# A change to a kernel

A Trainium2 kernel in Tile. Each change is traced through the code before it is run; then its result is given, and at the end why.

## The inputs

The reference program's inputs, by name, type and shape:

~~~text
x: float32 [2, 1024, 256]
cond_2048: float32 [2, 512]
itok_S_0_1023: int32 [1024]
cond_1024: float32 [2, 256]
mask_BxSx1_fk1: float32 [2, 1024, 1]
mask_BxS_ff1: float32 [2, 1024]
L0_cond_ln_w: float32 [256]
L0_cond_ln_b: float32 [256]
L0_cond_Wq: float32 [256, 256]
L0_cond_bq: float32 [256]
L0_cond_Wk: float32 [256, 256]
L0_cond_bk: float32 [256]
L0_cond_Wv: float32 [256, 256]
L0_cond_bv: float32 [256]
L0_cond_W_emb: float32 [512, 512]
L0_cond_b_emb: float32 [512]
L0_cond_ln2_w: float32 [256]
L0_cond_ln2_b: float32 [256]
L0_cond_W_out: float32 [256, 256]
L0_cond_b_out: float32 [256]
L1_cond_W_ada: float32 [512, 768]
L1_cond_b_ada: float32 [768]
L1_cond_gamma: float32 [256]
L1_cond_beta: float32 [256]
L1_cond_W_in: float32 [256, 1024]
L1_cond_conv_w: float32 [512, 1, 4]
L1_cond_conv_b: float32 [512]
L1_cond_W_xp: float32 [512, 96]
L1_cond_W_dt: float32 [64, 512]
L1_cond_b_dt: float32 [512]
L1_cond_A_log: float32 [512, 16]
L1_cond_D_param: float32 [512]
L1_cond_W_out: float32 [512, 256]
L2_cond_norm1_g: float32 [256]
L2_cond_norm1_b: float32 [256]
L2_cond_norm2_g: float32 [256]
L2_cond_norm2_b: float32 [256]
L2_cond_Wx: float32 [512, 256]
L2_cond_bx: float32 [512]
L2_cond_Wz: float32 [512, 256]
L2_cond_bz: float32 [512]
L2_cond_Wf: float32 [256, 512]
L2_cond_bf: float32 [256]
L2_cond_Wada: float32 [768, 512]
L2_cond_bada: float32 [768]
L2_cond_Wc1: float32 [512, 512]
L2_cond_bc1: float32 [512]
L2_cond_Wc2: float32 [512, 512]
L2_cond_bc2: float32 [512]
L2_cond_Wdbc1: float32 [96, 512]
L2_cond_Wdt1: float32 [512, 64]
L2_cond_bdt1: float32 [512]
L2_cond_Alog1: float32 [512, 16]
L2_cond_Dp1: float32 [512]
L2_cond_Wdbc2: float32 [96, 512]
L2_cond_Wdt2: float32 [512, 64]
L2_cond_bdt2: float32 [512]
L2_cond_Alog2: float32 [512, 16]
L2_cond_Dp2: float32 [512]
L3_cond_norm_w: float32 [256]
L3_cond_norm_b: float32 [256]
L3_cond_q_w: float32 [256, 256]
L3_cond_q_b: float32 [256]
L3_cond_k_w: float32 [256, 256]
L3_cond_k_b: float32 [256]
L3_cond_v_w: float32 [256, 256]
L3_cond_v_b: float32 [256]
L3_cond_emb_w: float32 [512, 512]
L3_cond_emb_b: float32 [512]
L3_cond_sb_norm_w: float32 [256]
L3_cond_sb_norm_b: float32 [256]
L3_cond_out_w: float32 [256, 256]
L3_cond_out_b: float32 [256]
~~~

## The kernel

This version passes the check below.

~~~python
from contextlib import ExitStack
import numpy as np
import concourse.bass as bass
import concourse.tile as tile
from concourse import mybir
from concourse._compat import with_exitstack
from concourse.masks import make_identity
F32 = mybir.dt.float32
I32 = mybir.dt.int32
AF = mybir.ActivationFunctionType
ALU = mybir.AluOpType
AX = mybir.AxisListType
PSUM = bass.MemoryType.PSUM
DRAM = bass.MemoryType.DRAM
P = 128
B, T, D = 2, 1024, 256
NB = T // P
E = 512
NM = E // P
NS = 16
R = 64
TH = 512
HD0 = 32
NG = 4
HD3 = 16
EPS = 1e-5
def _vec(v):
    return np.asarray(v).reshape(-1, P).T
def _mat(w):
    w = np.asarray(w)
    return w.reshape(-1, P, w.shape[1]).transpose(1, 0, 2)
def _per_channel(w):
    w = np.asarray(w).reshape(E, -1)
    return w.reshape(NM, P, -1).transpose(1, 0, 2).reshape(P, -1)
def _flat(*parts):
    return np.concatenate([np.asarray(p).reshape(P, -1) for p in parts], axis=1)
def _tall(w):
    w = np.asarray(w)
    return np.concatenate([w, np.zeros((P - w.shape[0], w.shape[1]), w.dtype)], axis=0)
def _interleave_bc(w):
    w = np.asarray(w)
    bc = w[:, R:].reshape(w.shape[0], 2, NS).transpose(0, 2, 1).reshape(w.shape[0], 2 * NS)
    return np.concatenate([w[:, :R], bc], axis=1)
def _pad_heads(w, at=None):
    w = np.asarray(w)
    w = w.reshape(-1, D // HD3, HD3)
    out = np.zeros((w.shape[0], D // HD3, 32), w.dtype)
    out[:, :, :HD3] = w
    if at is not None:
        out[:, :, HD3 + at] = 1.0
    return out.reshape(w.shape[0], -1)
def _columns(a):
    parts = {
        "ln_w": _vec(a["L0_cond_ln_w"]),
        "ln_b": _vec(a["L0_cond_ln_b"]),
        "bk": _vec(a["L0_cond_bk"]),
        "b_emb": _vec(a["L0_cond_b_emb"]),
        "ln2_w": _vec(a["L0_cond_ln2_w"]),
        "ln2_b": _vec(a["L0_cond_ln2_b"]),
        "b_ada1": _vec(a["L1_cond_b_ada"]),
        "gamma": _vec(a["L1_cond_gamma"]),
        "beta": _vec(a["L1_cond_beta"]),
        "conv_w": _per_channel(a["L1_cond_conv_w"]),
        "conv_b": _vec(a["L1_cond_conv_b"]),
        "bdt_0": _vec(a["L1_cond_b_dt"]),
        "D_0": _vec(a["L1_cond_D_param"]),
        "bz": _vec(a["L2_cond_bz"]),
        "bx": _vec(a["L2_cond_bx"]),
        "norm2_g": _vec(a["L2_cond_norm2_g"]),
        "norm2_b": _vec(a["L2_cond_norm2_b"]),
        "bc1": _vec(a["L2_cond_bc1"]),
        "bc2": _vec(a["L2_cond_bc2"]),
        "bdt_1": _vec(a["L2_cond_bdt1"]),
        "bdt_2": _vec(a["L2_cond_bdt2"]),
        "D_1": _vec(a["L2_cond_Dp1"]),
        "D_2": _vec(a["L2_cond_Dp2"]),
        "norm_w": _vec(a["L3_cond_norm_w"]),
        "norm_b": _vec(a["L3_cond_norm_b"]),
        "q_b": _vec(_pad_heads(np.asarray(a["L3_cond_q_b"])[None], 1)),
        "k_b": _vec(_pad_heads(np.asarray(a["L3_cond_k_b"])[None], 0)),
        "emb_b": _vec(a["L3_cond_emb_b"]),
        "sb_w": _vec(a["L3_cond_sb_norm_w"]),
        "sb_b": _vec(a["L3_cond_sb_norm_b"]),
        "A_0": _per_channel(a["L1_cond_A_log"]),
        "A_1": _per_channel(a["L2_cond_Alog1"]),
        "A_2": _per_channel(a["L2_cond_Alog2"]),
    }
    offs, n = {}, 0
    for k, v in parts.items():
        offs[k] = n
        n += v.shape[1]
    return offs, np.concatenate(list(parts.values()), axis=1)
def _layout(a):
    offs, cols = _columns(a)
    cond = np.asarray(a["cond_2048"])
    masks = [
        np.asarray(a["mask_BxSx1_fk1"]).reshape(B, T),
        np.asarray(a["mask_BxS_ff1"]).reshape(B, T),
    ]
    g = lambda name: np.asarray(a[name])
    arrays = {
        "x": g("x"),
        "idx": g("itok_S_0_1023").reshape(NB, P).T,
        "cond": cond.reshape(B, E // P, P).transpose(2, 1, 0),
        "cols": cols,
        "mask_rows": np.stack(masks),
        "mask_cols": np.concatenate([m.reshape(B * NB, P).T for m in masks], axis=1),
        "rows": np.concatenate(
            [
                g("L0_cond_bq"), g("L0_cond_bv"), g("L0_cond_b_out"),
                g("L1_cond_b_ada")[2 * D :],
                g("L2_cond_norm1_g"), g("L2_cond_norm1_b"), g("L2_cond_bada"), g("L2_cond_bf"),
                g("L3_cond_v_b"), g("L3_cond_out_b"),
            ]
        ),
        "w0": _flat(*(_mat(a[f"L0_cond_{n}"]) for n in ("Wq", "Wk", "Wv", "W_out"))),
        "w1a": _flat(_mat(a["L1_cond_W_in"])),
        "w1b": _flat(
            _mat(_interleave_bc(a["L1_cond_W_xp"])), _tall(a["L1_cond_W_dt"]), _mat(a["L1_cond_W_out"])
        ),
        "w2a": _flat(_mat(g("L2_cond_Wz").T), _mat(g("L2_cond_Wx").T)),
        "w2b": _flat(_mat(g("L2_cond_Wc1").T)),
        "w2c": _flat(_mat(g("L2_cond_Wc2").T)),
        "w2d": _flat(
            _mat(_interleave_bc(g("L2_cond_Wdbc1").T)), _mat(_interleave_bc(g("L2_cond_Wdbc2").T)),
            _tall(g("L2_cond_Wdt1").T), _tall(g("L2_cond_Wdt2").T), _mat(g("L2_cond_Wf").T),
        ),
        "w3a": _flat(_mat(_pad_heads(a["L3_cond_q_w"])), _mat(_pad_heads(a["L3_cond_k_w"]))),
        "w3b": _flat(_mat(a["L3_cond_v_w"]), _mat(a["L3_cond_out_w"])),
        "we0": _flat(_mat(a["L0_cond_W_emb"])),
        "we1": _flat(_mat(a["L1_cond_W_ada"])),
        "we2": _flat(_mat(g("L2_cond_Wada").T)),
        "we3": _flat(_mat(a["L3_cond_emb_w"])),
    }
    return offs, {k: np.ascontiguousarray(v) for k, v in arrays.items()}
@with_exitstack
def blocks_kernel(ctx: ExitStack, tc: tile.TileContext, d: dict, out: bass.AP, offs: dict):
    nc = tc.nc
    keep = ctx.enter_context(tc.tile_pool(name="keep", bufs=1))
    small = ctx.enter_context(tc.tile_pool(name="small", bufs=2))
    dram = ctx.enter_context(tc.tile_pool(name="scratch", bufs=2, space=DRAM))
    x_sb = keep.tile([P, B * NB, D], F32, name="x_sb")
    for b in range(B):
        for h in range(2):
            k0 = b * NB + h * (NB // 2)
            nc.sync.dma_start(
                x_sb[:, k0 : k0 + NB // 2, :],
                d["x"][b, h * TH : (h + 1) * TH, :].rearrange("(k p) d -> p k d", p=P),
            )
    cols = keep.tile([P, d["cols"].shape[1]], F32, name="cols")
    nc.scalar.dma_start(cols, d["cols"])
    cond = keep.tile([P, E // P, B], F32, name="cond")
    nc.scalar.dma_start(cond, d["cond"])
    mcols = keep.tile([P, 2 * B * NB], F32, name="mcols")
    nc.scalar.dma_start(mcols, d["mask_cols"])
    idx = keep.tile([P, NB], I32, name="idx")
    nc.scalar.dma_start(idx, d["idx"])
    ident = keep.tile([P, P], F32, name="ident")
    make_identity(nc, ident)
    def col(name, i=0, n=1):
        return cols[:, offs[name] + i : offs[name] + i + n]
    def load(name, tag, queue=None):
        t = wpool.tile([P, d[name].shape[1]], F32, name=name, tag=tag, bufs=4 if tag == "w8" else 1)
        (queue or nc.sync).dma_start(t, d[name])
        return t
    def bias_rows(pool, at, n, name):
        t = pool.tile([P, n * D], F32, name=name, bufs=1)
        nc.scalar.dma_start(t, d["rows"][at * D : (at + n) * D].partition_broadcast(P))
        return t
    def view(t, at, kb, n):
        return t[:, at : at + kb * n].rearrange("p (k n) -> p k n", n=n)
    a_neg = keep.tile([P, 3, NM, NS], F32, name="a_neg")
    a_flat = a_neg.rearrange("p a m n -> p (a m n)")
    nc.scalar.activation(a_flat, col("A_0", 0, 3 * NM * NS), AF.Exp)
    nc.vector.tensor_scalar(a_flat, a_flat, -1.0, None, ALU.mult)
    def layernorm(dst, src, nb):
        mv = small.tile([P, nb, 2], F32, name="mv")
        for k in range(nb):
            st = small.tile([P, 6], F32, name="st", bufs=4)
            nc.vector.bn_stats(st, src[:, k, :])
            nc.vector.bn_aggr(mv[:, k, :], st)
        rstd = small.tile([P, nb], F32, name="rstd")
        nc.vector.tensor_scalar(rstd, mv[:, :, 1], EPS, None, ALU.add)
        nc.scalar.activation(rstd, rstd, AF.Sqrt)
        nc.vector.reciprocal(rstd, rstd)
        for k in range(nb):
            nc.vector.tensor_scalar(
                dst[:, k, :], src[:, k, :], mv[:, k, 0:1], rstd[:, k : k + 1], ALU.subtract, ALU.mult
            )
    def to_features(src, evac):
        for kb in range(2):
            for h in range(2):
                ps = mm.tile([P, TH], F32, name="ps")
                for i in range(4):
                    nc.tensor.transpose(
                        ps[:, i * P : (i + 1) * P], src[:, h * 4 + i, kb * P : (kb + 1) * P], ident
                    )
                evac(kb, h, ps)
    def half(h):
        return slice(h * TH, (h + 1) * TH)
    def affine(dst, w, b):
        def evac(kb, h, ps):
            nc.scalar.activation(dst[:, kb, half(h)], ps, AF.Identity, bias=b(kb), scale=w(kb))
        return evac
    def linear_f(w, m0, nm, src, kbs, evac, rows=P):
        for m in range(nm):
            for h in range(2):
                ps = mm.tile([P, TH], F32, name="ps")
                for kb in range(kbs):
                    nc.tensor.matmul(
                        ps[:rows, :],
                        lhsT=w[:, kb, m0 + m * rows : m0 + (m + 1) * rows],
                        rhs=src[:, kb, half(h)],
                        start=kb == 0,
                        stop=kb == kbs - 1,
                    )
                evac(m, h, ps[:rows, :])
    def linear_t(w, src, kbs, evac):
        for k in range(0, NB, 2):
            ps = mm.tile([P, TH], F32, name="ps")
            for j in range(2):
                for kb in range(kbs):
                    nc.tensor.matmul(
                        ps[:, j * D : (j + 1) * D],
                        lhsT=src[:, kb, (k + j) * P : (k + j + 1) * P],
                        rhs=w[:, kb, :],
                        start=kb == 0,
                        stop=kb == kbs - 1,
                    )
            evac(k, ps.rearrange("p (j n) -> p j n", j=2))
    def over(row, n):
        return row.unsqueeze(1).to_broadcast([P, n, D])
    def add_residual(b, bias):
        def evac(k, ps):
            t = work.tile([P, 2, D], F32, name="res", bufs=3)
            nc.vector.tensor_tensor(t, ps, over(bias, 2), ALU.add)
            xs = x_sb[:, b * NB + k : b * NB + k + 2, :]
            nc.gpsimd.tensor_tensor(xs, xs, t, ALU.add)
        return evac
    def add_gated(b, gate, src_of):
        def evac(k, ps):
            t = work.tile([P, 2, D], F32, name="res", bufs=3)
            nc.vector.tensor_tensor(t, src_of(k, ps), over(gate, 2), ALU.mult)
            xs = x_sb[:, b * NB + k : b * NB + k + 2, :]
            nc.gpsimd.tensor_tensor(xs, xs, t, ALU.add)
        return evac
    sc = keep.tile([P, E // P, B], F32, name="sc")
    nc.scalar.activation(sc, cond, AF.Silu)
    mods = {
        n: (keep.tile([P, 2, B], F32, name=f"mod_w{n}"), keep.tile([P, 2, B], F32, name=f"mod_b{n}"))
        for n in (0, 1, 3)
    }
    gate1 = keep.tile([P, B, D], F32, name="gate1")
    gate2 = keep.tile([P, B, D], F32, name="gate2")
    w1m = keep.tile([P, B, D], F32, name="w1m")
    b1m = keep.tile([P, B, D], F32, name="b1m")
    def conditioning(pool):
        scb = pool.tile([P, E // P, B, P], F32, name="scb")
        nc.vector.tensor_copy(scb, sc.unsqueeze(3).to_broadcast([P, E // P, B, P]))
        we = {}
        for n in (0, 1, 2, 3):
            t = pool.tile([P, d[f"we{n}"].shape[1]], F32, name=f"we{n}")
            nc.sync.dma_start(t, d[f"we{n}"])
            we[n] = t.rearrange("p (k n) -> p k n", k=E // P)
        r1 = bias_rows(pool, 3, 1, "r1")
        r2 = bias_rows(pool, 4, 5, "r2")
        def as_columns(n, bias, scale_at, shift_at, w, b):
            ps = mm.tile([P, TH], F32, name="ps")
            for m in range(4):
                for kb in range(E // P):
                    nc.tensor.matmul(
                        ps[:, m * B : (m + 1) * B],
                        lhsT=we[n][:, kb, m * P : (m + 1) * P],
                        rhs=sc[:, kb, :],
                        start=kb == 0,
                        stop=kb == E // P - 1,
                    )
            e = small.tile([P, 4, B], F32, name="e")
            nc.vector.tensor_tensor(
                e,
                ps[:, : 4 * B].rearrange("p (m b) -> p m b", b=B),
                col(bias, 0, 4).unsqueeze(2).to_broadcast([P, 4, B]),
                ALU.add,
            )
            scale, shift = e[:, scale_at : scale_at + 2, :], e[:, shift_at : shift_at + 2, :]
            wm, bm = mods[n]
            cb = lambda name: col(name, 0, 2).unsqueeze(2).to_broadcast([P, 2, B])
            nc.vector.scalar_tensor_tensor(wm, scale, 1.0, cb(w), ALU.add, ALU.mult)
            nc.vector.scalar_tensor_tensor(bm, scale, 1.0, cb(b), ALU.add, ALU.mult)
            nc.vector.tensor_tensor(bm, bm, shift, ALU.add)
        def as_rows(n, b, at, width):
            ps = mm.tile([P, TH], F32, name="ps")
            for kb in range(E // P):
                nc.tensor.matmul(
                    ps[:, :width],
                    lhsT=scb[:, kb, b, :],
                    rhs=we[n][:, kb, at : at + width],
                    start=kb == 0,
                    stop=kb == E // P - 1,
                )
            return ps[:, :width]
        as_columns(0, "b_emb", 0, 2, "ln2_w", "ln2_b")
        as_columns(1, "b_ada1", 2, 0, "gamma", "beta")
        as_columns(3, "emb_b", 0, 2, "sb_w", "sb_b")
        for b in range(B):
            nc.vector.tensor_tensor(gate1[:, b, :], as_rows(1, b, 2 * D, D), r1, ALU.add)
            nc.vector.tensor_tensor(gate2[:, b, :], as_rows(2, b, 2 * D, D), r2[:, 4 * D :], ALU.add)
            ss = pool.tile([P, 2, D], F32, name="ss")
            nc.vector.tensor_tensor(
                ss.rearrange("p a d -> p (a d)"), as_rows(2, b, 0, 2 * D), r2[:, 2 * D : 4 * D], ALU.add
            )
            nc.vector.scalar_tensor_tensor(
                w1m[:, b, :], ss[:, 1, :], 1.0, r2[:, 0:D], ALU.add, ALU.mult
            )
            nc.vector.scalar_tensor_tensor(
                b1m[:, b, :], ss[:, 1, :], 1.0, r2[:, D : 2 * D], ALU.add, ALU.mult
            )
            nc.vector.tensor_tensor(b1m[:, b, :], b1m[:, b, :], ss[:, 0, :], ALU.add)
    def modulated_out(b, y, n, w, bias):
        layernorm(y, y, NB)
        wm, bm = mods[n]
        hT = work.tile([P, 2, T], F32, name="hT", tag="t8")
        def evac(kb, h, ps):
            nc.scalar.activation(
                hT[:, kb, half(h)], ps, AF.Silu, bias=bm[:, kb, b : b + 1], scale=wm[:, kb, b : b + 1]
            )
        to_features(y, evac)
        linear_t(w, hT, 2, add_residual(b, bias))
    def layer0(b):
        xb = x_sb[:, b * NB : (b + 1) * NB, :]
        t8 = lambda name, shape: work.tile(shape, F32, name=name, tag="t8")
        xn = t8("xn", [P, NB, D])
        layernorm(xn, xb, NB)
        xT = t8("xT", [P, 2, T])
        to_features(xn, affine(xT, lambda kb: col("ln_w", kb), lambda kb: col("ln_b", kb)))
        mrow = work.tile([P, T], F32, name="mrow", bufs=2)
        nc.scalar.dma_start(mrow, d["mask_rows"][0, b, :].partition_broadcast(P))
        nc.gpsimd.tensor_scalar(mrow, mrow, -1.0, 1.0, ALU.mult, ALU.add)
        nc.gpsimd.tensor_scalar(mrow, mrow, -1e6, None, ALU.mult)
        kT = t8("kT", [P, 2, T])
        def evac_k(m, h, ps):
            nc.vector.scalar_tensor_tensor(
                kT[:, m, half(h)], ps, col("bk", m), mrow[:, half(h)], ALU.add, ALU.add
            )
        linear_f(wk, 0, 2, xT, 2, evac_k)
        ksum = small.tile([P, 2], F32, name="ksum")
        for m in range(2):
            kmax = small.tile([P, 1], F32, name="kmax")
            nc.vector.tensor_reduce(kmax, kT[:, m, :], AX.X, ALU.max, negate=True)
            nc.scalar.activation(
                kT[:, m, :], kT[:, m, :], AF.Exp, bias=kmax, accum_out=ksum[:, m : m + 1]
            )
        nc.vector.reciprocal(ksum, ksum)
        k = t8("k", [P, NB, D])
        for t in range(0, NB, 2):
            ps = mm.tile([P, TH], F32, name="ps")
            for j in range(2):
                for m in range(2):
                    at = j * D + m * P
                    nc.tensor.transpose(
                        ps[:, at : at + P], kT[:, m, (t + j) * P : (t + j + 1) * P], ident
                    )
            nc.scalar.copy(k[:, t : t + 2, :], ps.rearrange("p (j n) -> p j n", j=2))
        v = t8("v", [P, NB, D])
        def evac_v(t, ps):
            nc.vector.tensor_tensor(v[:, t : t + 2, :], ps, over(bv, 2), ALU.add)
            for j in range(2):
                c = b * NB + t + j
                nc.vector.tensor_scalar(
                    v[:, t + j, :], v[:, t + j, :], mcols[:, c : c + 1], None, ALU.mult
                )
        linear_t(wv, xT, 2, evac_v)
        q = t8("q", [P, NB, D])
        linear_t(
            wq, xT, 2,
            lambda t, ps: nc.vector.tensor_tensor(q[:, t : t + 2, :], ps, over(bq, 2), ALU.add),
        )
        nh = NB * D // HD0
        qh = q.rearrange("p k (h e) -> p (k h) e", e=HD0)
        qmax = small.tile([P, nh], F32, name="qmax")
        nc.vector.tensor_reduce(qmax, qh, AX.X, ALU.max)
        nc.vector.tensor_tensor(qh, qh, qmax.unsqueeze(2).to_broadcast([P, nh, HD0]), ALU.subtract)
        nc.scalar.activation(q, q, AF.Exp)
        qsum = small.tile([P, nh], F32, name="qsum")
        nc.vector.tensor_reduce(qsum, qh, AX.X, ALU.add)
        nc.vector.reciprocal(qsum, qsum)
        nc.gpsimd.tensor_tensor(qh, qh, qsum.unsqueeze(2).to_broadcast([P, nh, HD0]), ALU.mult)
        qT = t8("qT", [P, 2, T])
        to_features(q, lambda kb, h, ps: nc.scalar.copy(qT[:, kb, half(h)], ps))
        att = work.tile([P, 2, P], F32, name="att", bufs=2)
        nc.vector.memset(att, 0.0)
        for m in range(2):
            ps = mm.tile([P, TH], F32, name="ps")
            for t in range(NB):
                nc.tensor.matmul(
                    ps[:, :P],
                    lhsT=k[:, t, m * P : (m + 1) * P],
                    rhs=v[:, t, m * P : (m + 1) * P],
                    start=t == 0,
                    stop=t == NB - 1,
                )
            for j in range(P // HD0):
                s = slice(j * HD0, (j + 1) * HD0)
                nc.vector.tensor_scalar(att[s, m, s], ps[s, s], ksum[s, m : m + 1], None, ALU.mult)
        y = t8("y", [P, NB, D])
        for t in range(0, NB, 2):
            ps = mm.tile([P, TH], F32, name="ps")
            for j in range(2):
                for m in range(2):
                    at = j * D + m * P
                    nc.tensor.matmul(
                        ps[:, at : at + P],
                        lhsT=qT[:, m, (t + j) * P : (t + j + 1) * P],
                        rhs=att[:, m, :],
                        start=True,
                        stop=True,
                    )
            nc.scalar.copy(y[:, t : t + 2, :], ps.rearrange("p (j n) -> p j n", j=2))
        modulated_out(b, y, 0, wo, bo)
    def ssm(n, u, w_dbc, w_dt, finish):
        dbc = work.tile([R + 2 * NS, T], F32, name="dbc", bufs=1)
        linear_f(
            w_dbc, 0, 1, u, NM,
            lambda m, h, ps: nc.scalar.copy(dbc[:, half(h)], ps),
            rows=R + 2 * NS,
        )
        bc_d = dram.tile([2 * NS, T], F32, name="bc_d")
        nc.sync.dma_start(bc_d, dbc[R:, :])
        dt = work.tile([P, NM, T], F32, name="dt", tag="big")
        dtu = work.tile([P, NM, T], F32, name="dtu", tag="big")
        for pair in range(0, NM, 2):
            ex = work.tile([P, 2, T], F32, name="ex", tag="t8")
            for i in range(2):
                m = pair + i
                for h in range(2):
                    ps = mm.tile([P, TH], F32, name="ps")
                    nc.tensor.matmul(
                        ps, lhsT=w_dt[:R, m * P : (m + 1) * P], rhs=dbc[:R, half(h)], start=True, stop=True
                    )
                    nc.scalar.activation(ex[:, i, half(h)], ps, AF.Abs, bias=col(f"bdt_{n}", m))
                    nc.vector.tensor_scalar(
                        dt[:, m, half(h)], ps, col(f"bdt_{n}", m), 0.0, ALU.add, ALU.max
                    )
            lg = dtu[:, pair : pair + 2, :]
            nc.scalar.activation(ex, ex, AF.Exp, scale=-1.0)
            nc.scalar.activation(lg, ex, AF.Ln, bias=1.0)
            for i in range(2):
                m = pair + i
                lost = work.tile([P, T], F32, name="lost", tag="t4")
                nc.vector.tensor_scalar(lost, ex[:, i, :], 1.0, 1.0, ALU.add, ALU.subtract)
                nc.gpsimd.tensor_tensor(lost, ex[:, i, :], lost, ALU.subtract)
                nc.gpsimd.tensor_tensor(lost, lg[:, i, :], lost, ALU.add)
                nc.vector.tensor_tensor(dt[:, m, :], dt[:, m, :], lost, ALU.add)
                nc.gpsimd.tensor_tensor(dtu[:, m, :], dt[:, m, :], u[:, m, :], ALU.mult)
        last = small.tile([P, NS, NM], F32, name="last")
        for h in range(2):
            ys = [accp.tile([P, TH], F32, name="acc") for _ in range(NM)]
            for s in range(NS):
                if s % 2 == 0:
                    bc = work.tile([P, 4, TH], F32, name="bc", bufs=2)
                    nc.sync.dma_start(bc, bc_d[2 * s : 2 * s + 4, half(h)].partition_broadcast(P))
                for m in range(NM):
                    da = work.tile([P, TH], F32, name="da", bufs=3)
                    nc.scalar.activation(
                        da, dt[:, m, half(h)], AF.Exp, scale=a_neg[:, n, m, s : s + 1]
                    )
                    st = work.tile([P, TH], F32, name="state", bufs=4)
                    nc.gpsimd.tensor_tensor(st, dtu[:, m, half(h)], bc[:, 2 * (s % 2), :], ALU.mult)
                    nc.vector.tensor_tensor_scan(
                        st, da, st, 0.0 if h == 0 else last[:, s, m : m + 1], ALU.mult, ALU.add
                    )
                    if h == 0:
                        nc.scalar.copy(last[:, s, m : m + 1], st[:, TH - 1 : TH])
                    nc.vector.tensor_tensor(st, st, bc[:, 2 * (s % 2) + 1, :], ALU.mult)
                    nc.tensor.matmul(ys[m], lhsT=ident, rhs=st, start=s == 0, stop=s == NS - 1)
            for m in range(NM):
                finish(m, h, ys[m])
    def layer1(b, xd):
        xg = work.tile([P, NB, D], F32, name="xg", tag="t8")
        for k in range(NB):
            gather(xg[:, k, :], xd, k)
        layernorm(xg, xg, NB)
        hT = work.tile([P, 2, T], F32, name="hT", tag="t8")
        wm, bm = mods[1]
        to_features(
            xg, affine(hT, lambda kb: wm[:, kb, b : b + 1], lambda kb: bm[:, kb, b : b + 1])
        )
        w_in = view(w1a, 0, 2, 2 * E)
        xm = work.tile([P, NM, T], F32, name="xm", tag="big")
        sz = work.tile([P, NM, T], F32, name="sz", tag="big")
        raw = {}
        def evac_x(m, h, ps):
            if h == 0:
                raw[m] = work.tile([P, 3 + T], F32, name="raw", tag="t4")
                nc.vector.memset(raw[m][:, :3], 0.0)
            nc.scalar.copy(raw[m][:, 3 + h * TH : 3 + (h + 1) * TH], ps)
            if h == 0:
                return
            cw = lambda k: col("conv_w", 4 * m + k)
            acc = work.tile([P, T], F32, name="conv", tag="t4")
            nc.vector.tensor_scalar(acc, raw[m][:, 3:], cw(3), col("conv_b", m), ALU.mult, ALU.add)
            for k in range(3):
                nc.vector.scalar_tensor_tensor(
                    acc, raw[m][:, k : k + T], cw(k), acc, ALU.mult, ALU.add
                )
            nc.scalar.activation(xm[:, m, :], acc, AF.Silu)
        linear_f(w_in, 0, NM, hT, 2, evac_x)
        linear_f(
            w_in, E, NM, hT, 2,
            lambda m, h, ps: nc.scalar.activation(sz[:, m, half(h)], ps, AF.Silu),
        )
        nx = NM * (R + 2 * NS)
        def finish(m, h, ps):
            o = xm[:, m, half(h)]
            nc.vector.scalar_tensor_tensor(o, o, col("D_0", m), ps, ALU.mult, ALU.add)
            nc.vector.tensor_tensor(o, o, sz[:, m, half(h)], ALU.mult)
        ssm(0, xm, view(w1b, 0, NM, R + 2 * NS), w1b[:, nx : nx + E], finish)
        y = work.tile([P, NB, D], F32, name="y1", tag="t8")
        yd = dram.tile([T, D], F32, name="yd")
        def evac_y(k, ps):
            nc.scalar.copy(y[:, k : k + 2, :], ps)
        linear_t(view(w1b, nx + E, NM, D), xm, NM, evac_y)
        nc.sync.dma_start(yd.rearrange("(k p) d -> p k d", p=P), y)
        yg = work.tile([P, NB, D], F32, name="yg", tag="t8")
        for k in range(NB):
            gather(yg[:, k, :], yd, k)
        evac = add_gated(b, gate1[:, b, :], lambda k, _: yg[:, k : k + 2, :])
        for k in range(0, NB, 2):
            evac(k, None)
    def gather(dst, src, k):
        nc.gpsimd.indirect_dma_start(
            out=dst,
            out_offset=None,
            in_=src,
            in_offset=bass.IndirectOffsetOnAxis(ap=idx[:, k : k + 1], axis=0),
            bounds_check=T - 1,
            oob_is_err=False,
        )
    def layer2(b):
        xb = x_sb[:, b * NB : (b + 1) * NB, :]
        skip = work.tile([P, NB, D], F32, name="skip", tag="t8")
        layernorm(skip, xb, NB)
        nc.gpsimd.tensor_tensor(skip, skip, over(w1m[:, b, :], NB), ALU.mult)
        nc.vector.tensor_tensor(skip, skip, over(b1m[:, b, :], NB), ALU.add)
        evac = add_gated(b, gate2[:, b, :], lambda _, t: t)
        for k in range(0, NB, 2):
            t = work.tile([P, 2, D], F32, name="sb", tag="res", bufs=3)
            nc.gpsimd.tensor_tensor(t, skip[:, k : k + 2, :], over(bf, 2), ALU.add)
            evac(k, t)
        layernorm(skip, skip, NB)
        xT = work.tile([P, 2, T], F32, name="xT", tag="t8")
        to_features(skip, affine(xT, lambda kb: col("norm2_g", kb), lambda kb: col("norm2_b", kb)))
        mz = work.tile([P, NM, T], F32, name="mz", tag="big")
        linear_f(
            view(w2a, 0, 2, E), 0, NM, xT, 2,
            lambda m, h, ps: nc.vector.tensor_scalar(
                mz[:, m, half(h)], ps, col("bz", m), None, ALU.add
            ),
        )
        z1 = work.tile([P, NM, T], F32, name="z1", tag="big")
        z2 = work.tile([P, NM, T], F32, name="z2", tag="big")
        linear_f(
            view(w2b, 0, NM, E), 0, NM, mz, NM,
            lambda m, h, ps: nc.scalar.activation(
                z1[:, m, half(h)], ps, AF.Identity, bias=col("bc1", m)
            ),
        )
        linear_f(
            view(w2c, 0, NM, E), 0, NM, mz, NM,
            lambda m, h, ps: nc.vector.tensor_scalar(
                z2[:, m, half(1 - h)][:, ::-1], ps, col("bc2", m), None, ALU.add
            ),
        )
        nx, at = NM * (R + 2 * NS), 2 * NM * (R + 2 * NS)
        def finish_of(z, n):
            def finish(m, h, ps):
                o = z[:, m, half(h)]
                nc.vector.scalar_tensor_tensor(o, o, col(f"D_{n}", m), ps, ALU.mult, ALU.add)
            return finish
        ssm(1, z1, view(w2d, 0, NM, R + 2 * NS), w2d[:, at : at + E], finish_of(z1, 1))
        ssm(2, z2, view(w2d, nx, NM, R + 2 * NS), w2d[:, at + E : at + 2 * E], finish_of(z2, 2))
        def evac_x(m, h, ps):
            act = work.tile([P, TH], F32, name="act", tag="da", bufs=3)
            nc.scalar.activation(act, ps, AF.Silu, bias=col("bx", m))
            o = z1[:, m, half(h)]
            nc.vector.tensor_tensor(o, o, z2[:, m, half(1 - h)][:, ::-1], ALU.add)
            nc.gpsimd.tensor_tensor(o, o, act, ALU.mult)
        linear_f(view(w2a, 2 * E, 2, E), 0, NM, xT, 2, evac_x)
        linear_t(
            view(w2d, at + 2 * E, NM, D), z1, NM, add_gated(b, gate2[:, b, :], lambda _, ps: ps)
        )
    def attention_inputs(b):
        xb = x_sb[:, b * NB : (b + 1) * NB, :]
        xn = work.tile([P, NB, D], F32, name="xn", tag="t8")
        layernorm(xn, xb, NB)
        xT = work.tile([P, 2, T], F32, name="xT", tag="t8")
        to_features(xn, affine(xT, lambda kb: col("norm_w", kb), lambda kb: col("norm_b", kb)))
        mrow = work.tile([1, T], F32, name="mrow3", bufs=1)
        nc.scalar.dma_start(mrow, d["mask_rows"][1, b : b + 1, :])
        nc.vector.tensor_scalar(mrow, mrow, -1.0, 1.0, ALU.mult, ALU.add)
        nc.vector.tensor_scalar(mrow, mrow, -1e6, None, ALU.mult)
        mrow_d = dram.tile([1, T], F32, name="mrow_d")
        nc.sync.dma_start(mrow_d, mrow)
        def queries_and_keys(g):
            q = work.tile([P, T], F32, name="q3", bufs=3)
            k = work.tile([P, T], F32, name="k3", bufs=3)
            linear_f(
                view(w3a, 2 * E, 2, E), g * P, 1, xT, 2,
                lambda m, h, ps: nc.scalar.activation(
                    k[:, half(h)], ps, AF.Identity, bias=col("k_b", g)
                ),
            )
            for j in range(4):
                r = 32 * j + HD3 + 1
                nc.sync.dma_start(k[r : r + 1, :], mrow_d)
            linear_f(
                view(w3a, 0, 2, E), g * P, 1, xT, 2,
                lambda m, h, ps: nc.vector.tensor_scalar(
                    q[:, half(h)], ps, col("q_b", g), None, ALU.add
                ),
            )
            return q, k
        vp = vps[b]
        def evac_v(t, ps):
            tmp = work.tile([P, 2, D], F32, name="res", bufs=3)
            nc.vector.tensor_tensor(tmp, ps, over(bv3, 2), ALU.add)
            for j in range(2):
                c = (B + b) * NB + t + j
                nc.gpsimd.tensor_scalar(
                    vp[:, t + j, :, :HD3],
                    tmp[:, j, :].rearrange("p (h e) -> p h e", e=HD3),
                    mcols[:, c : c + 1], None, ALU.mult,
                )
        linear_t(view(w3b, 0, 2, D), xT, 2, evac_v)
        y = work.tile([P, NB, D], F32, name="y3", bufs=2)
        return queries_and_keys, vp, y
    def maxima(q, k, negm, half_max):
        for t in range(NB):
            for h in range(2):
                for jp in range(2):
                    s = scp.tile([P, 2, TH], F32, name="s")
                    for i in range(2):
                        r = slice(64 * jp + 32 * i, 64 * jp + 32 * i + 32)
                        nc.tensor.matmul(
                            s[:, i, :], lhsT=q[r, t * P : (t + 1) * P], rhs=k[r, half(h)],
                            start=True, stop=True,
                        )
                    nc.vector.tensor_reduce(
                        half_max[:, h, t, 2 * jp : 2 * jp + 2], s, AX.X, ALU.max, negate=True
                    )
                    yield
        nc.vector.tensor_tensor(
            negm[:, :, :, HD3], half_max[:, 0, :, :], half_max[:, 1, :, :], ALU.min
        )
        for h in range(2):
            ps = mm.tile([P, TH], F32, name="ps")
            for i in range(4):
                nc.tensor.transpose(
                    ps[:, i * P : (i + 1) * P],
                    negm[:, 4 * h + i, :, :].rearrange("p a e -> p (a e)"),
                    ident,
                )
            nc.vector.tensor_tensor(q[:, half(h)], q[:, half(h)], ps, ALU.add)
    def weighted(q, k, vp, y, g):
        for h in range(2):
            av = accp.tile([P, TH], F32, name="av")
            for t in range(NB):
                ps = []
                for jp in (1, 0):
                    s = scp.tile([P, 2, TH], F32, name="s")
                    for i in range(2):
                        r = slice(64 * jp + 32 * i, 64 * jp + 32 * i + 32)
                        nc.tensor.matmul(
                            s[:, i, :], lhsT=k[r, t * P : (t + 1) * P], rhs=q[r, half(h)],
                            start=True, stop=True,
                        )
                    p = work.tile([P, 2, TH], F32, name="p", bufs=6)
                    nc.scalar.activation(p, s, AF.Exp)
                    ps.insert(0, p)
                    if jp == 1:
                        yield
                for j in range(4):
                    nc.tensor.matmul(
                        av[32 * j : 32 * j + 32, :], lhsT=vp[:, t, 4 * g + j, :],
                        rhs=ps[j // 2][:, j % 2, :], start=t == 0, stop=t == NB - 1,
                    )
                yield
            avs = work.tile([P, TH], F32, name="avs", bufs=2)
            nc.vector.tensor_copy(avs, av)
            ps = mm.tile([P, TH], F32, name="ps")
            for i in range(4):
                nc.tensor.transpose(ps[:, i * P : (i + 1) * P], avs[:, i * P : (i + 1) * P], ident)
            pv = ps.rearrange("p (t j e) -> p t j e", j=4, e=32)
            rs = small.tile([P, 4, 4], F32, name="rs")
            nc.vector.reciprocal(rs, pv[:, :, :, HD3])
            for i in range(4):
                nc.vector.tensor_tensor(
                    y[:, 4 * h + i, 64 * g : 64 * (g + 1)].rearrange("p (j e) -> p j e", e=HD3),
                    pv[:, i, :, :HD3],
                    rs[:, i, :].unsqueeze(2).to_broadcast([P, 4, HD3]),
                    ALU.mult,
                )
    def together(*steps):
        steps = list(steps)
        while steps:
            steps = [s for s in steps if next(s, steps) is not steps]
    def layer3(negms, half_maxs):
        parts = [attention_inputs(b) for b in range(B)]
        groups = [(b, g) for b in range(B) for g in range(NG)]
        def first_pass(n):
            b, g = groups[n]
            qk.append(parts[b][0](g))
            return maxima(*qk[n], negms[n % 2], half_maxs[n % 2])
        qk = []
        together(first_pass(0))
        for n, (b, g) in enumerate(groups):
            steps = [first_pass(n + 1)] if n + 1 < len(groups) else []
            together(*steps, weighted(*qk[n], *parts[b][1:], g))
            if g == NG - 1:
                modulated_out(b, parts[b][2], 3, view(w3b, 2 * D, 2, D), bo3)
                nc.sync.dma_start(
                    out[b].rearrange("(k p) d -> p k d", p=P), x_sb[:, b * NB : (b + 1) * NB, :]
                )
    with ExitStack() as first:
        wpool = first.enter_context(tc.tile_pool(name="weights", bufs=1))
        w0 = load("w0", "w8")
        wq, wk, wv, wo = (view(w0, i * 2 * D, 2, D) for i in range(4))
        w1a = load("w1a", "w8")
        w1b = load("w1b", "w8")
        mm = first.enter_context(tc.tile_pool(name="mm", bufs=4, space=PSUM))
        accp = first.enter_context(tc.tile_pool(name="acc", bufs=4, space=PSUM))
        xds = []
        with tc.tile_pool(name="setup", bufs=1) as setup, tc.tile_pool(name="work0", bufs=8) as work:
            r0 = bias_rows(work, 0, 3, "r0")
            bq, bv, bo = (r0[:, i * D : (i + 1) * D] for i in range(3))
            conditioning(setup)
            for b in range(B):
                layer0(b)
                xd = dram.tile([T, D], F32, name="xd")
                nc.sync.dma_start(
                    xd.rearrange("(k p) d -> p k d", p=P), x_sb[:, b * NB : (b + 1) * NB, :]
                )
                xds.append(xd)
        w2a = load("w2a", "w8")
        w2d = load("w2d", "w11")
        w2b = load("w2b", "w8")
        with tc.tile_pool(name="work1", bufs=2) as t8p:
            work = _Tags(t8p, {"t8": 2, "t4": 3, "big": 4})
            for b in range(B):
                layer1(b, xds[b])
            bf = bias_rows(t8p, 9, 1, "bf")
            w2c = load("w2c", "w8")
            for b in range(B):
                layer2(b)
    with ExitStack() as last_layer:
        accp = last_layer.enter_context(tc.tile_pool(name="av3", bufs=2, space=PSUM))
        scp = last_layer.enter_context(tc.tile_pool(name="s3", bufs=3, space=PSUM))
        mm = _Banks(scp)
        t8p = last_layer.enter_context(tc.tile_pool(name="work3", bufs=1))
        work = _Tags(t8p, {"t8": 4})
        wpool = t8p
        w3a = load("w3a", "w3a")
        w3b = load("w3b", "w3b")
        r3 = bias_rows(t8p, 10, 2, "r3")
        bv3, bo3 = r3[:, :D], r3[:, D:]
        vps, negms, half_maxs = [], [], []
        for i in range(2):
            t = t8p.tile([P, NB, D // HD3, 32], F32, name=f"vp{i}")
            nc.gpsimd.memset(t, 0.0)
            nc.gpsimd.memset(t[:, :, :, HD3 : HD3 + 1], 1.0)
            vps.append(t)
            t = t8p.tile([P, NB, 4, 32], F32, name=f"negm{i}")
            nc.gpsimd.memset(t, 0.0)
            negms.append(t)
            half_maxs.append(t8p.tile([P, 2, NB, 4], F32, name=f"half_max{i}"))
        layer3(negms, half_maxs)
class _Banks:
    def __init__(self, pool):
        self.pool = pool
    def tile(self, shape, dtype, *, name):
        return self.pool.tile([P, 2, TH], dtype, name="s")[:, 0, :]
class _Tags:
    def __init__(self, pool, bufs):
        self.pool, self.bufs = pool, bufs
    def tile(self, shape, dtype, *, name, tag="", bufs=None):
        return self.pool.tile(shape, dtype, name=name, tag=tag, bufs=bufs or self.bufs.get(tag))
def kernel(**inputs):
    import concourse.bacc as bacc
    from concourse.bass_utils import run_bass_kernel_spmd as run
    offs, arrays = _layout(inputs)
    nc = bacc.Bacc("TRN2", target_bir_lowering=False, num_devices=1)
    drams = {
        k: nc.dram_tensor(f"in_{k}", v.shape, mybir.dt.from_np(v.dtype), kind="ExternalInput").ap()
        for k, v in arrays.items()
    }
    out = nc.dram_tensor("out_x", (B, T, D), F32, kind="ExternalOutput").ap()
    with tile.TileContext(nc) as tc:
        blocks_kernel(tc, drams, out, offs)
    r = run(nc, [{f"in_{k}": v for k, v in arrays.items()}], core_ids=[0])
    return r.results[0]["out_x"]
~~~

## The check

Each version is built for the chip and then run in the instruction-level simulator with its race detector on. The run must end, and the outputs must be finite and agree with the reference within bounds. A version can fail by a data race, a semaphore race, a deadlock, NaN or inf, wrong values, a read of memory that it has not written, or a refusal by the build. The simulator fills memory that was never written with NaN and refuses most reads of bytes that still belong to an earlier tile. Tile gives a tile its slot at its first write; tiles of one tag take their slots in the order in which the code first writes them, while other ready work may be reordered; a deadlock over slots is found when the kernel is built.

## Change 1, to the kernel above

~~~diff
--- before.py
+++ after.py
@@ -10,6 +10,8 @@
 AF = mybir.ActivationFunctionType
 ALU = mybir.AluOpType
 AX = mybir.AxisListType
+PE, ACT = mybir.EngineType.PE, mybir.EngineType.Activation
+DVE, POOL = mybir.EngineType.DVE, mybir.EngineType.Pool
 PSUM = bass.MemoryType.PSUM
 DRAM = bass.MemoryType.DRAM
 P = 128
@@ -37,10 +39,6 @@
 def _tall(w):
     w = np.asarray(w)
     return np.concatenate([w, np.zeros((P - w.shape[0], w.shape[1]), w.dtype)], axis=0)
-def _interleave_bc(w):
-    w = np.asarray(w)
-    bc = w[:, R:].reshape(w.shape[0], 2, NS).transpose(0, 2, 1).reshape(w.shape[0], 2 * NS)
-    return np.concatenate([w[:, :R], bc], axis=1)
 def _pad_heads(w, at=None):
     w = np.asarray(w)
     w = w.reshape(-1, D // HD3, HD3)
@@ -116,13 +114,13 @@
         "w0": _flat(*(_mat(a[f"L0_cond_{n}"]) for n in ("Wq", "Wk", "Wv", "W_out"))),
         "w1a": _flat(_mat(a["L1_cond_W_in"])),
         "w1b": _flat(
-            _mat(_interleave_bc(a["L1_cond_W_xp"])), _tall(a["L1_cond_W_dt"]), _mat(a["L1_cond_W_out"])
+            _mat(a["L1_cond_W_xp"]), _tall(a["L1_cond_W_dt"]), _mat(a["L1_cond_W_out"])
         ),
         "w2a": _flat(_mat(g("L2_cond_Wz").T), _mat(g("L2_cond_Wx").T)),
         "w2b": _flat(_mat(g("L2_cond_Wc1").T)),
         "w2c": _flat(_mat(g("L2_cond_Wc2").T)),
         "w2d": _flat(
-            _mat(_interleave_bc(g("L2_cond_Wdbc1").T)), _mat(_interleave_bc(g("L2_cond_Wdbc2").T)),
+            _mat(g("L2_cond_Wdbc1").T), _mat(g("L2_cond_Wdbc2").T),
             _tall(g("L2_cond_Wdt1").T), _tall(g("L2_cond_Wdt2").T), _mat(g("L2_cond_Wf").T),
         ),
         "w3a": _flat(_mat(_pad_heads(a["L3_cond_q_w"])), _mat(_pad_heads(a["L3_cond_k_w"]))),
@@ -160,7 +158,7 @@
     def col(name, i=0, n=1):
         return cols[:, offs[name] + i : offs[name] + i + n]
     def load(name, tag, queue=None):
-        t = wpool.tile([P, d[name].shape[1]], F32, name=name, tag=tag, bufs=4 if tag == "w8" else 1)
+        t = wpool.tile([P, d[name].shape[1]], F32, name=name, tag=tag, bufs=3 if tag == "w8" else 1)
         (queue or nc.sync).dma_start(t, d[name])
         return t
     def bias_rows(pool, at, n, name):
@@ -232,14 +230,14 @@
         return row.unsqueeze(1).to_broadcast([P, n, D])
     def add_residual(b, bias):
         def evac(k, ps):
-            t = work.tile([P, 2, D], F32, name="res", bufs=3)
+            t = work.tile([P, 2, D], F32, name="res", bufs=2)
             nc.vector.tensor_tensor(t, ps, over(bias, 2), ALU.add)
             xs = x_sb[:, b * NB + k : b * NB + k + 2, :]
             nc.gpsimd.tensor_tensor(xs, xs, t, ALU.add)
         return evac
     def add_gated(b, gate, src_of):
         def evac(k, ps):
-            t = work.tile([P, 2, D], F32, name="res", bufs=3)
+            t = work.tile([P, 2, D], F32, name="res", bufs=2)
             nc.vector.tensor_tensor(t, src_of(k, ps), over(gate, 2), ALU.mult)
             xs = x_sb[:, b * NB + k : b * NB + k + 2, :]
             nc.gpsimd.tensor_tensor(xs, xs, t, ALU.add)
@@ -418,16 +416,25 @@
             nc.scalar.copy(y[:, t : t + 2, :], ps.rearrange("p (j n) -> p j n", j=2))
         modulated_out(b, y, 0, wo, bo)
     def ssm(n, u, w_dbc, w_dt, finish):
-        dbc = work.tile([R + 2 * NS, T], F32, name="dbc", bufs=1)
+        dbc = work.tile([R + 2 * NS, T], F32, name="dbc", tag="t4")
         linear_f(
             w_dbc, 0, 1, u, NM,
             lambda m, h, ps: nc.scalar.copy(dbc[:, half(h)], ps),
             rows=R + 2 * NS,
         )
-        bc_d = dram.tile([2 * NS, T], F32, name="bc_d")
-        nc.sync.dma_start(bc_d, dbc[R:, :])
+        c_d = dram.tile([NS, T], F32, name="c_d")
+        nc.sync.dma_start(c_d, dbc[R + NS :, :])
+        bT = work.tile([P, NB, 2 * NS], F32, name="bT", bufs=1)
+        ps = mm.tile([P, TH], F32, name="ps")
+        for i in range(NB):
+            nc.tensor.transpose(
+                ps[:, i * 2 * NS : (i + 1) * 2 * NS],
+                dbc[R:, i * P : (i + 1) * P],
+                ident[R : R + 2 * NS, R : R + 2 * NS],
+            )
+        nc.scalar.copy(bT.rearrange("p i n -> p (i n)"), ps[:, : NB * 2 * NS])
         dt = work.tile([P, NM, T], F32, name="dt", tag="big")
-        dtu = work.tile([P, NM, T], F32, name="dtu", tag="big")
+        dtuT = work.tile([P, NB, E], F32, name="dtuT", tag="big")
         for pair in range(0, NM, 2):
             ex = work.tile([P, 2, T], F32, name="ex", tag="t8")
             for i in range(2):
@@ -441,40 +448,91 @@
                     nc.vector.tensor_scalar(
                         dt[:, m, half(h)], ps, col(f"bdt_{n}", m), 0.0, ALU.add, ALU.max
                     )
-            lg = dtu[:, pair : pair + 2, :]
             nc.scalar.activation(ex, ex, AF.Exp, scale=-1.0)
-            nc.scalar.activation(lg, ex, AF.Ln, bias=1.0)
+            losts = []
             for i in range(2):
-                m = pair + i
                 lost = work.tile([P, T], F32, name="lost", tag="t4")
                 nc.vector.tensor_scalar(lost, ex[:, i, :], 1.0, 1.0, ALU.add, ALU.subtract)
                 nc.gpsimd.tensor_tensor(lost, ex[:, i, :], lost, ALU.subtract)
-                nc.gpsimd.tensor_tensor(lost, lg[:, i, :], lost, ALU.add)
+                losts.append(lost)
+            nc.scalar.activation(ex, ex, AF.Ln, bias=1.0)
+            for i in range(2):
+                m, lost = pair + i, losts[i]
+                nc.gpsimd.tensor_tensor(lost, ex[:, i, :], lost, ALU.add)
                 nc.vector.tensor_tensor(dt[:, m, :], dt[:, m, :], lost, ALU.add)
-                nc.gpsimd.tensor_tensor(dtu[:, m, :], dt[:, m, :], u[:, m, :], ALU.mult)
-        last = small.tile([P, NS, NM], F32, name="last")
-        for h in range(2):
-            ys = [accp.tile([P, TH], F32, name="acc") for _ in range(NM)]
-            for s in range(NS):
-                if s % 2 == 0:
-                    bc = work.tile([P, 4, TH], F32, name="bc", bufs=2)
-                    nc.sync.dma_start(bc, bc_d[2 * s : 2 * s + 4, half(h)].partition_broadcast(P))
-                for m in range(NM):
-                    da = work.tile([P, TH], F32, name="da", bufs=3)
-                    nc.scalar.activation(
-                        da, dt[:, m, half(h)], AF.Exp, scale=a_neg[:, n, m, s : s + 1]
-                    )
-                    st = work.tile([P, TH], F32, name="state", bufs=4)
-                    nc.gpsimd.tensor_tensor(st, dtu[:, m, half(h)], bc[:, 2 * (s % 2), :], ALU.mult)
-                    nc.vector.tensor_tensor_scan(
-                        st, da, st, 0.0 if h == 0 else last[:, s, m : m + 1], ALU.mult, ALU.add
-                    )
-                    if h == 0:
-                        nc.scalar.copy(last[:, s, m : m + 1], st[:, TH - 1 : TH])
-                    nc.vector.tensor_tensor(st, st, bc[:, 2 * (s % 2) + 1, :], ALU.mult)
-                    nc.tensor.matmul(ys[m], lhsT=ident, rhs=st, start=s == 0, stop=s == NS - 1)
-            for m in range(NM):
-                finish(m, h, ys[m])
+                nc.gpsimd.tensor_tensor(lost, dt[:, m, :], u[:, m, :], ALU.mult)
+                for h in range(2):
+                    ps = mm.tile([P, TH], F32, name="ps")
+                    for k in range(4):
+                        at = (4 * h + k) * P
+                        nc.tensor.transpose(ps[:, k * P : (k + 1) * P], lost[:, at : at + P], ident)
+                    nc.scalar.copy(
+                        dtuT[:, 4 * h : 4 * h + 4, m * P : (m + 1) * P],
+                        ps.rearrange("p (k e) -> p k e", k=4),
+                    )
+        last = small.tile([P, NS, NM], F32, name="last", bufs=1)
+        slots = [(h, s, m) for h in range(2) for s in range(NS) for m in range(NM)]
+        bxT, cb, da, bx, st, hc, ys = {}, {}, {}, {}, {}, {}, {}
+        def scaled(h, s, m):
+            t = bxT[h, s, m] = work.tile([P, E], F32, name="bxT", bufs=7)
+            nc.scalar.activation(
+                t, dtuT[:, 4 * h + m, :], AF.Identity, scale=bT[:, 4 * h + m, s : s + 1]
+            )
+            if m == 0:
+                cb[h, s] = work.tile([P, TH], F32, name="cb", bufs=3)
+                nc.sync.dma_start(cb[h, s], c_d[s, half(h)].partition_broadcast(P))
+        def decay(h, s, m):
+            t = da[h, s, m] = work.tile([P, TH], F32, name="da", bufs=3)
+            nc.scalar.activation(t, dt[:, m, half(h)], AF.Exp, scale=a_neg[:, n, m, s : s + 1])
+        def turned(h, s, m):
+            t = bx[h, s, m] = mm.tile([P, TH], F32, name="ps")
+            for i in range(4):
+                nc.tensor.transpose(
+                    t[:, i * P : (i + 1) * P], bxT[h, s, i][:, m * P : (m + 1) * P], ident
+                )
+        def scan(h, s, m):
+            if m % 2 == 0:
+                st[h, s, m] = work.tile([P, 2, TH], F32, name="state", bufs=3)
+                st[h, s, m + 1] = st[h, s, m]
+            t = st[h, s, m]
+            nc.vector.tensor_tensor_scan(
+                t[:, m % 2, :], da.pop((h, s, m)), bx.pop((h, s, m)),
+                0.0 if h == 0 else last[:, s, m : m + 1], ALU.mult, ALU.add,
+            )
+            if h == 0 and m % 2 == 1:
+                nc.vector.tensor_copy(last[:, s, m - 1 : m + 1], t[:, :, TH - 1])
+        def weighted_state(h, s, m):
+            t = hc[h, s, m] = work.tile([P, TH], F32, name="hc", bufs=3)
+            nc.gpsimd.tensor_tensor(t, st[h, s, m][:, m % 2, :], cb[h, s], ALU.mult)
+        def summed(h, s, m):
+            if s == 0 and m == 0:
+                ys[h] = [accp.tile([P, TH], F32, name="acc") for _ in range(4)]
+            for i in range(4):
+                nc.tensor.matmul(
+                    ys[h][i][:, m * P : (m + 1) * P], lhsT=hc[h, s, m][:, i * P : (i + 1) * P],
+                    rhs=ident, is_transpose=True, start=s == 0 and m == 0,
+                    stop=s == NS - 1 and m == NM - 1,
+                )
+            if s == NS - 1 and m == NM - 1:
+                yT = [work.tile([P, E], F32, name="yT", tag="bxT", bufs=7) for _ in range(4)]
+                for i in range(4):
+                    if i % 2:
+                        nc.scalar.copy(yT[i], ys[h][i])
+                    else:
+                        nc.vector.tensor_copy(yT[i], ys[h][i])
+                for j in range(NM):
+                    ps = mm.tile([P, TH], F32, name="ps")
+                    for i in range(4):
+                        nc.tensor.transpose(
+                            ps[:, i * P : (i + 1) * P], yT[i][:, j * P : (j + 1) * P], ident
+                        )
+                    finish(j, h, ps)
+        stages = [(scaled, 6), (decay, 2), (turned, 2), (scan, 0), (weighted_state, 0), (summed, -2)]
+        with tc.manual_schedule(engines={PE, ACT, DVE, POOL}):
+            for at in range(-6, len(slots) + 2):
+                for stage, ahead in stages:
+                    if 0 <= at + ahead < len(slots):
+                        stage(*slots[at + ahead])
     def layer1(b, xd):
         xg = work.tile([P, NB, D], F32, name="xg", tag="t8")
         for k in range(NB):
@@ -544,7 +602,7 @@
         nc.vector.tensor_tensor(skip, skip, over(b1m[:, b, :], NB), ALU.add)
         evac = add_gated(b, gate2[:, b, :], lambda _, t: t)
         for k in range(0, NB, 2):
-            t = work.tile([P, 2, D], F32, name="sb", tag="res", bufs=3)
+            t = work.tile([P, 2, D], F32, name="sb", tag="res", bufs=2)
             nc.gpsimd.tensor_tensor(t, skip[:, k : k + 2, :], over(bf, 2), ALU.add)
             evac(k, t)
         layernorm(skip, skip, NB)
@@ -622,7 +680,7 @@
             return q, k
         vp = vps[b]
         def evac_v(t, ps):
-            tmp = work.tile([P, 2, D], F32, name="res", bufs=3)
+            tmp = work.tile([P, 2, D], F32, name="res", bufs=2)
             nc.vector.tensor_tensor(tmp, ps, over(bv3, 2), ALU.add)
             for j in range(2):
                 c = (B + b) * NB + t + j
~~~

### Trace

1. The hunks, in order.
   - Engine names `PE, ACT, DVE, POOL` are added.
   - `_interleave_bc` goes, so the dbc columns are R, then 16 B, then 16 C.
   - Tag `w8` goes from 4 to 3 slots, and `res` from 3 to 2.
   - `ssm`, first part: `dbc` moves to tag `t4`; `c_d` (DRAM) and `bT` are new; `dtuT` [P,8,512] replaces `dtu`; `ex` holds the Ln in place, with two `lost` tiles open.
   - `ssm`, loop: 128 slots run through six stages, with tags `bxT` 7, `cb` 3, `da` 3, `state` 3, `hc` 3, PSUM `ps` 4 and `acc` 4. `yT` shares tag `bxT`. PE, ACT, DVE and POOL are under `manual_schedule`.
   - `sb` and `tmp` in tag `res` get 2 slots.

2. Weights. `w8` takes w0, w1a, w1b, w2a, w2b, w2c in that order. With 3 slots, w2a takes w0's slot and w2b takes w1a's. Does w2b's load, written before `layer1`, lock up, given that w1a is read in `layer1`? The load sits on `nc.sync`, which is not among the manual engines. Other ready work may pass it, and no `layer1` instruction reads w2b. Its first reader is in `layer2`. No cycle appears.

3. Space while work1 is open, in bytes.
   - keep: x_sb 16384, cols 300×4 = 1200, four modulation tiles 8192, a_neg 768, ident 512, the rest about 320, giving about 27376.
   - small: about 2000.
   - weights: 3×8192 + 11264 = 35840.
   - work1: t8 16384, t4 3×4128 = 12384, big 65536, bxT 14336, cb 6144, da 6144, state 12288, hc 6144, bT 1024, res 4096, bf 1024, giving 145504.
   - The total is about 210720. The Trainium skill's SBUF page leaves about 208 KiB = 212992 usable, so it fits by about 2 KiB.

4. `bT`: `dbc[R:, ...]` covers partitions 64..95 and the identity block is `ident[R : R + 2 * NS, R : R + 2 * NS]`, on the same partitions. Eight outputs of 32 columns fill 256 columns of one bank. B is at columns 0..15, so `bT[:, 4 * h + m, s : s + 1]` is B of state s for that token block. C is stored from `dbc[R + NS :, :]`, rows 80..95, and `c_d[s, half(h)]` matches it. The layouts agree.

5. Softplus: `lost` = ex − ((ex+1)−1) is taken before `nc.scalar.activation(ex, ex, AF.Ln, bias=1.0)` overwrites ex, and Ln is added afterwards. The value is the old one. `lost` then takes dt·u and is transposed into `dtuT`. Tag `t4` holds dbc and two `lost`, which is 3 of 3. The next pair's `lost` waits only for the previous pair's transposes.

6. `scan`: inputs are `da` in SBUF and `bx` in PSUM, so there is one PSUM tensor. `last` is written for h=0 in pairs after m=1 and m=3, and read at h=1, 64 slots later. `weighted_state` on POOL reads `st` and `cb`, both SBUF. Legal.

7. `summed`: `start=s == 0 and m == 0` clears the bank's bits once; m=1..3 at s=0 find clear bits in disjoint columns and overwrite, and later s must add. Would an is_transpose matmul add? The Trainium skill's PSUM page says a 1- or 2-byte transpose never accumulates, and that an fp32 transpose sets the bit. It does not state outright that an fp32 one adds. This stays open and carries little weight.

8. `bxT` slots in the steady state. At trip `at` the order is scaled(at+6), decay(at+2), turned(at+2), scan(at), weighted_state(at), summed(at-2). turned(4g+3) is the last reader of tiles 4g..4g+3 and is issued at at=4g+1, after scaled(4g+7). That makes eight tiles for seven slots. Is it a cycle? The ACT write of 4g+7 waits for PE's turned(4g+3). That transpose reads tiles already written and takes the `ps` slot of 4g-1, scanned at trip 4g-1 with a decay from trip 4g-3. PE needs nothing later on ACT, so ACT merely waits. First case: tile 7 at at=1 waits for turned(3). It closes with PE's own independence.

9. `ps` slots: turned(at+2) leaves at, at+1 and at+2 live, 3 of 4, and scan(at) frees one.

10. The end of the first half, where `yT` enters tag `bxT`. summed(63), which is (h,s,m) = (0,15,3), runs at at=65. Already issued in that trip are scaled(71) and turned(67). turned(67) is (1,0,3), so tiles 64..67 are released. Tiles 68..71, that is (1,1,0..3), are written, and their readers are turned(68)..turned(71) at trips 66..69. Four of seven slots are therefore occupied and three are free.

11. `yT = [... tag="bxT", bufs=7) for _ in range(4)]` needs four. `yT[0]`, `yT[1]` and `yT[2]` take the three free slots. `yT[3]`, written by `nc.scalar.copy(yT[i], ys[h][i])`, needs a fourth. What can release one?
   - `yT[0..2]`: their last readers are the j=3 transposes. On PE these follow j=0, i=3, which reads `yT[3]`.
   - Tiles 68..71: none is released before turned(71), since every turned of the group reads all four (`bxT[h, s, i]` for i in 0..3). turned(68)..turned(71) come after the `yT` transposes in the code, and PE is in the manual set.

   So `yT[3]` waits for PE, and PE waits for `yT[3]`.

12. Could scaled(68..71) fall after `yT`? They are issued at trips 62..65, scaled being the first stage of each trip, and tiles of one tag are first written in code order. Could PE run turned(68) early? `engines={PE, ACT, DVE, POOL}` holds PE to the written order; its implementation is not printed. Even apart from that, bx 68 is a later tile of tag `ps` than the four `finish` tiles. Its first write must follow theirs, and only four banks serve that tag. At j=0 the `ps` tile cannot be released without `yT[3]`. With j0 stuck, and j1 and j2 likewise needing `yT[3]`, j3 can take the fourth bank only once 66 and 67 are scanned. bx 68 then has none.

13. The second half: summed(127) runs at at=129, where no scaled tile is left, so four `yT` fit. Only the h=0 boundary fails, and every `ssm` call meets it, first in `layer1(0)`. `acc` is not involved: `ys[1]` opens at at=66.

14. Weighing. The tag is one slot short at the half boundary, with 4 prefetched tiles plus 4 `yT` against 7. The wait is circular on every schedule that keeps the stated order, and slot deadlocks are found at the build, before any value is computed. The accumulating transpose of step 7 is only an open point and would be met later. The forecast is a deadlock over the `bxT` slots.

Verdict before the run: it deadlocks (chance of passing: 5 in 100).

### Result

The version deadlocked.

~~~text
DeadlockException: Deadlock detected!
Tile w2b_963 (needed by I-964, InstDMACopy from kernel.py::162) is waiting for a slot of tag 'w8' of pool 'weights' (bufs=3); all of that tag's slots are held by w1a_101, w1b_103, w2a_959.
Tile cb_2583 (needed by I-2584, InstDMACopy from kernel.py::483) is waiting for a slot of tag 'cb' (without tag= or offset=, a tile's tag is its name) of pool 'work1' (bufs=3); all of that tag's slots are held by cb_2336, cb_2406, cb_2511.
Tile yT_2476 (needed by I-2480, InstTensorCopy from kernel.py::520) is waiting for a slot of tag 'bxT' of pool 'work1' (bufs=7); all of that tag's slots are held by bxT_2404, bxT_2423, bxT_2440, bxT_2457, yT_2473, yT_2474, yT_2475.
If the tiles on a line above must be live at the same time, raise bufs= for their tag or give some of them another tag.
  line 855, in kernel: with tile.TileContext(nc) as tc:
~~~

## Trying a fix

Steps 10 and 11 found it: yT_2476 is `yT[3]`, and the seven `bxT` holders are four prefetched tiles, bxT_2404 to bxT_2457, plus yT_2473 to yT_2475. A repair needs 8192 bytes elsewhere; one `t8` slot has exactly that and is free during the loop.

~~~diff
--- before.py
+++ after.py
@@ -515,5 +515,6 @@
                 )
             if s == NS - 1 and m == NM - 1:
-                yT = [work.tile([P, E], F32, name="yT", tag="bxT", bufs=7) for _ in range(4)]
+                yt = work.tile([P, 4, E], F32, name="yT", tag="t8")
+                yT = [yt[:, i, :] for i in range(4)]
                 for i in range(4):
                     if i % 2:
~~~

All four parts now share one `t8` slot, so `bxT` holds only prefetched tiles. In `layer2`, `xT` keeps the other slot, and the second half's tile waits only for the first half's transposes. No tag grows, so the space total stands. The w2b and cb lines should clear as followers. The main risk is what the deadlock hid: whether an fp32 transpose accumulates in `summed`. Chance of passing: 82 in 100.

The patched version passed the check.

The pass confirms that the shared tag `bxT`, not the w2b or cb line, was the fault: those two waits went with it. It also shows that in the simulator the fp32 transposes of `summed` add; the patched version was not run on a chip. The patch cures the fault. It gives up freeing each part of `yT` separately. The try said that a repair needs 8192 bytes elsewhere. That holds only for moving all four parts: one more `bxT` slot takes 2048 bytes, and by step 3's estimate 8 slots would just fit; no run tested that.

## Why change 1 failed

Two rules decide it: tiles of one tag are first written in code order, and a slot comes back only after its tile's last reader. A burst that shares a prefetch tag must therefore fit beside those prefetched tiles that cannot be freed until the burst has been read. Before the change there was no such burst: each `finish` read its `acc` bank directly, and no result tile borrowed the slots of a tag filled ahead.

On a chip. The build stops while the instructions are being ordered, so no program exists and nothing reaches a chip.

The trace in hindsight. The forecast of a deadlock was right, and by the true cause: steps 10 and 11 decided it, and the message confirms step 10's count tile for tile. Step 2's finding of no cycle for w2b holds: that line of the message follows from the stalled `layer1`. Step 12 leaned on `manual_schedule`, whose code is not printed, but its separate argument over the four `ps` banks stands on the tag rule. The doubt of step 7, whether an fp32 `is_transpose` matmul adds, could not be answered by a build that stopped. The patched version keeps those lines and its values agree with the reference, so in the simulator it adds; that settles nothing about the chip. The step 3 sum recounts to 210720.

To carry over. When a software pipeline lends its prefetch tag to a burst of result tiles in mid-stream, count the tiles already prefetched at that trip plus the burst against `bufs`. Then check whether the instructions that free the prefetched tiles must come after the burst's readers, be it by the order of an engine or by the first-write order of another tag.
